# Graph convolution, then top-two mixture-of-experts feed-forward with a shared expert

A Trainium2 kernel in raw Bass, and a series of changes to it. Each change is traced through the code, then its result is given.

The kernel first works through 64 graphs in groups of four, and gpsimd scatters each token's row, with its weight and its destination index, into `routed` at a slot chosen by expert. Once a table built on dve is ready, 72 tiles of 256 rows run as a software pipeline: sp loads a tile into one of four `rows` slots, pe transposes it and multiplies by its expert's weights, act and dve form the hidden values and `y`, and gpsimd scatters `y` into `parts`. In each tile step `tx`, `t0`, `t1` and `t2` are four consecutive tiles, newest first, so tile t is `tx` in step t and `t2` in step t+3. A last phase adds the two routed parts to `x2` and stores the result. Counting semaphores order all engines and DMAs; most compute counters rise by one per tile, and each DMA adds 16.

## The inputs

The reference program's inputs, by name, type and shape:

~~~text
x: float32 [64, 128, 128]
adj: float32 [64, 128, 128]
L0_gnn_weight: float32 [128, 128]
L0_gnn_bias: float32 [128]
L0_ffn_Wr: float32 [128, 8]
L0_ffn_W1s: float32 [128, 512]
L0_ffn_b1s: float32 [512]
L0_ffn_W2s: float32 [512, 128]
L0_ffn_b2s: float32 [128]
L0_ffn_W1p: float32 [8, 128, 512]
L0_ffn_b1p: float32 [8, 512]
L0_ffn_W2p: float32 [8, 512, 128]
L0_ffn_b2p: float32 [8, 128]
~~~

## The kernel

This version passes the check below. Parts that the changes do not touch are left out, as marked.

~~~python
from contextlib import ExitStack
import concourse.bass as bass
from concourse import mybir
ACT = mybir.ActivationFunctionType
ALU = mybir.AluOpType
AX = mybir.AxisListType
F32 = mybir.dt.float32
F16 = mybir.dt.float16
I32 = mybir.dt.int32
U32 = mybir.dt.uint32
GRAPHS, NODES, D = 64, 128, 128
F, EXPERTS, RANKS = 512, 8, 2
TOKENS = GRAPHS * NODES
J = 4
GROUPS = GRAPHS // J
GT = J * NODES
C = F // 128
EPS = 1e-5
TILE = 256
TILES = RANKS * TOKENS // TILE + EXPERTS
REGION = TOKENS + TILE
SPARE = EXPERTS * REGION
SPARE_TILES = EXPERTS
PADS = EXPERTS + SPARE_TILES
ROW = D + 2
SHARED = EXPERTS
WSPAN = 4 * F
XS, WS, HS = 4096.0, 256.0, 64.0
BS = 1024.0
class Group:
    def __init__(self, k, u):
        self.half = k + u // 2
        self.slot = u % 2
        self.number = self.half * 2 + self.slot
        self.done = self.number + 1
class Tile:
    def __init__(self, k, v):
        self.quarter, self.slot4 = k + v // 4, v % 4
        self.half, self.slot = k * 2 + v // 2, v % 2
        self.number = k * 4 + v
        self.done = self.number + 1
def waiter(eng):
    def wait(sem, value):
        if not (isinstance(value, int) and value <= 0):
            eng.wait_ge(sem, value)
    return wait
def build(nc, x, adj, gw, gb, wr, w1s, b1s, w2s, b2s, w1p, b1p, w2p, b2p, out):
    routed = nc.dram_tensor("routed_rows", (SPARE + SPARE_TILES * TILE, ROW), F32, kind="Internal").ap()
    parts = nc.dram_tensor("routed_parts", (RANKS * TOKENS + PADS * TILE, D), F32, kind="Internal").ap()
    with ExitStack() as ctx:
        def sb(name, shape, dt=F32):
            return ctx.enter_context(nc.sbuf_tensor(name, shape, dt))
        def sem(name):
            return ctx.enter_context(nc.semaphore(name))
        banks = ctx.enter_context(nc.psum_tensor("banks", [128, 8, 512], F32))
# ... lines 56 to 66 left out
        wg = sb("wg", [128, D])
        w16 = sb("w16", [128, (EXPERTS + 1) * WSPAN], F16)
        wr16 = sb("wr16", [128, 2, EXPERTS], F16)
        b2_rows, b2 = sb("b2_rows", [EXPERTS + 1, D]), sb("b2", [128, EXPERTS + 1])
# ... lines 71 to 95 left out
        place_of = sb("place_of", [128, RANKS, J, EXPERTS])
        slots = sb("slots", [128, 2, RANKS, J], I32)
        gap, gap_s, odds, den = (sb(n, [128, J]) for n in ("gap", "gap_s", "odds", "den"))
        h = sb("h", [128, 2, 512])
        h16 = sb("h16", [128, 2, 2, C, 512], F16)
        yT = sb("yT", [128, 2, 512])
        pad = sb("pad", [128, PADS, 2, ROW])
        counts = sb("counts", [1, EXPERTS])
        tiles_i, tiles_f = sb("tiles_i", [1, 2, EXPERTS], I32), sb("tiles_f", [1, EXPERTS])
        tiles_end = sb("tiles_end", [1, 4, EXPERTS])
        pad_f = sb("pad_f", [1, EXPERTS])
        pad_at = sb("pad_at", [1, EXPERTS], I32)
        tile_no = sb("tile_no", [1, TILES])
        past = sb("past", [1, TILES, EXPERTS])
        past_tiles = sb("past_tiles", [1, TILES, EXPERTS])
        tile_e, tile_before = sb("tile_e", [1, TILES]), sb("tile_before", [1, TILES])
        tile_off, tile_row_f = sb("tile_off", [1, TILES]), sb("tile_row_f", [1, TILES])
        tile_row, tile_w, tile_b = (sb(n, [1, TILES], I32) for n in ("tile_row", "tile_w", "tile_b"))
        rows = sb("rows", [128, 4, 2, ROW])
        y = sb("y", [128, 2, 2, D])
        part_t = sb("part_t", [128, 2, RANKS, 8, D])
        sum_t = sb("sum_t", [128, 2, 8, D])
        row16 = row[:, :, :, :, :].bitcast(F16)
        row32 = row[:, :, :, :, :].bitcast(I32)
        rows16 = rows[:, :, :, :].bitcast(F16)
        rows32 = rows[:, :, :, :].bitcast(I32)
        pad32 = pad[:, :, :, :].bitcast(I32)
        bank_z = banks[:, 0, :].rearrange("p (j n) -> p j n", j=J)
        bank_g = banks[:, 1, :].rearrange("p (j n) -> p j n", j=J)
        bank_x = banks[:, 2, :].bitcast(F16).rearrange("p (a n) -> p a n", a=2)
        bank_l = banks[:, 3, :]
        logits = bank_l[:, 0:J * EXPERTS].rearrange("p (j e) -> p j e", j=J)
        before = bank_l[:, 64:64 + J * EXPERTS].rearrange("p (j e) -> p j e", j=J)
        bank_y, bank_r = banks[:, 6, :], banks[:, 7, :]
        s_const_in = sem("const_loaded")
        s_w_in = [sem(f"w_loaded{n}") for n in range(2)]
        s_x_in = [sem(f"x_loaded{n}") for n in range(2)]
        s_adj_in = [sem(f"adj_loaded{n}") for n in range(2)]
        s_scattered = [sem(f"rows_scattered{n}") for n in range(2)]
        s_spare, s_padded = sem("spare_written"), sem("padding_written")
        s_rows_in = [sem(f"rows_loaded{n}") for n in range(4)]
        s_y_out = [sem(f"y_scattered{n}") for n in range(2)]
        s_part_in = [sem(f"parts_loaded{n}") for n in range(2)]
        s_out = [sem(f"out_stored{n}") for n in range(2)]
        s_apart = sem("waits_apart")
        (s_zero, s_cpool, s_cdve, s_shift, s_w1sum, s_w1hi, s_w1lo, s_w2hi, s_w2lo, s_wr_shift, s_wrsum,
         s_wr_hi, s_wr_lo, s_gb_scaled, s_gb_hi, s_gb_lo, s_b2_turned, s_b2) = (sem(n) for n in (
             "zeroed", "pool_constants", "dve_constants", "w1_shift", "w1_sum", "w1_high", "w1_low", "w2_high",
             "w2_low", "wr_shift_s", "wr_sum", "wr_high", "wr_low", "gb_scaled", "gb_high", "gb_low", "b2_turned", "b2_ready"))
        (s_adj_turned, s_adjT, s_z, s_zT, s_g, s_x2, s_stats1, s_mom1, s_veps1, s_rstd1, s_xn, s_stats2, s_mom2,
         s_veps2, s_rstd2, s_xs, s_hi, s_lo, s_dup, s_dest, s_x_turned, s_xT, s_logits, s_top, s_top_at, s_pick_no,
         s_picks, s_both, s_before, s_seen_now, s_seen, s_place, s_place_of, s_slots, s_gap, s_gap_s, s_odds,
         s_den, s_w_first, s_w_second) = (sem(n) for n in (
             "adj_turned", "adjT_ready", "z_done", "zT_ready", "graph_done", "x2_ready", "stats1_done",
             "moments1", "var1_eps", "rstd1_ready", "xn_ready", "stats2_done", "moments2", "var2_eps",
             "rstd2_ready", "xs_ready", "x_high", "x_low", "row_copied", "dest_ready", "x_turned", "xT_ready",
             "logits_done", "top_values", "top_indices", "pick_numbers", "picks_ready", "both_ready",
             "before_done", "seen_now_s", "seen_ready", "place_ready", "place_of_ready", "slots_ready", "gap_s0",
             "gap_scaled", "odds_ready", "den_ready", "weight_first", "weight_second"))
        s_up, s_gelu, s_hhi, s_hlo = sem("up_done"), sem("gelu_done"), sem("h_high"), sem("h_low")
        s_down, s_yT, s_y_turned, s_y = sem("down_done"), sem("yT_ready"), sem("y_turned"), sem("y_ready")
        s_counts, s_table, s_chain = sem("counts_done"), sem("table_ready"), sem("table_steps")
        (t_x_turned, t_xT, t_up, t_gelu, t_hhi, t_hlo, t_down, t_yT, t_y_turned, t_y) = (sem(n) for n in (
            "tile_x_turned", "tile_xT", "tile_up", "tile_gelu", "tile_h_high", "tile_h_low", "tile_down",
            "tile_yT", "tile_y_turned", "tile_y"))
        s_part_sum, s_sum = sem("part_sum"), sem("sum_ready")
        def w16_at(base, layer, part, c):
            start = base + (2 * layer + part) * F + c * 128
            if isinstance(start, int):
                return w16[:, start:start + 128]
            return w16[:, bass.ds(start, 128)]
        def wait_apart(eng, *waits):
            waits = [(s, v) for s, v in waits if not (isinstance(v, int) and v <= 0)]
            for s, v in waits:
                eng.wait_ge(s, v)
            if not all(isinstance(v, int) for s, v in waits):
                eng.sem_inc(s_apart, 1)
        PARTS = ((0, 0), (0, 1), (1, 0))
        block = ctx.enter_context(nc.Block())
        @block.sync
        def _(sp):
            wait = waiter(sp)
            sp.dma_start(wr_in[:, :], wr).then_inc(s_const_in, 16)
            sp.dma_start(wg[:, :], gw).then_inc(s_const_in, 16)
            for j in range(J):
                for p in (0, 32):
                    sp.dma_start(bias_f[p:p + 1, j * D:(j + 1) * D],
                                 gb.rearrange("(a n) -> a n", a=1)).then_inc(s_const_in, 16)
            sp.dma_start(b2_rows[0:EXPERTS, :], b2p).then_inc(s_const_in, 16)
            sp.dma_start(b2_rows[SHARED:SHARED + 1, :], b2s.rearrange("(a d) -> a d", a=1)).then_inc(s_const_in, 16)
            for n in range(EXPERTS + 1):
                wait(s_w1sum, n - 1)
                wait(s_w2hi, n - 1)
                wait(s_w2lo, n - 1)
                first, bias, second = (w1p[n], b1p[n], w2p[n]) if n < EXPERTS else (w1s, b1s, w2s)
                sp.dma_start(b_in[:, n % 2, :], bias.rearrange("(a n) -> a n", a=1)).then_inc(s_w_in[n % 2], 16)
                sp.dma_start(w_in[:, n % 2, 0, :], first).then_inc(s_w_in[n % 2], 16)
                sp.dma_start(w_in[:, n % 2, 1, :].rearrange("p (c d) -> p c d", c=C),
                             second.rearrange("(c p) d -> p c d", p=128)).then_inc(s_w_in[n % 2], 16)
            def load(g):
                wait(s_x2, g.number - 1)
                wait(s_adj_turned, g.number - 1)
                graphs = bass.ds(g.number * J, J)
                sp.dma_start(x_t[:, g.slot, :, :], x[graphs].rearrange("b n d -> n b d")).then_inc(s_x_in[g.slot], 16)
                sp.dma_start(adj_t[:, g.slot, :, :],
                             adj[graphs].rearrange("b n d -> n b d")).then_inc(s_adj_in[g.slot], 16)
            load(Group(0, 0))
            load(Group(0, 1))
            with sp.Fori(1, GROUPS // 2) as k:
                for u in range(2):
                    load(Group(k, u))
            sp.wait_ge(s_cpool, 1)
            sp.dma_start(routed[SPARE:SPARE + SPARE_TILES * TILE, :].rearrange("(n p a) r -> p n a r", p=128, a=2),
                         pad[:, EXPERTS:PADS, :, :]).then_inc(s_spare, 16)
            for n in range(2):
                sp.wait_ge(s_scattered[n], 16 * J * RANKS * GROUPS // 2)
            sp.wait_ge(s_table, 1)
            for e in range(EXPERTS):
                at = sp.value_load(pad_at[0:1, e:e + 1], min_val=0, max_val=SPARE - TILE)
                sp.dma_start(routed[bass.ds(at, TILE), :].rearrange("(p a) r -> p a r", a=2),
                             pad[:, e, :, :]).then_inc(s_padded, 16)
            sp.wait_ge(s_padded, 16 * EXPERTS)
            sp.wait_ge(s_spare, 16)
            def load_rows(t, col):
                wait_apart(sp, (t_y, t.number - 3))
                wait_apart(sp, (s_y_out[t.slot], (t.half - 1) * 32))
                at = sp.value_load(tile_row[0:1, col], min_val=0, max_val=SPARE + (SPARE_TILES - 1) * TILE)
                sp.dma_start(rows[:, t.slot4, :, :],
                             routed[bass.ds(at, TILE), :].rearrange("(p a) r -> p a r", a=2)).then_inc(
                                 s_rows_in[t.slot4], 16)
            for n in range(4):
                load_rows(Tile(0, n), slice(n, n + 1))
            with sp.Fori(1, TILES // 4) as k:
                for v in range(4):
                    t = Tile(k, v)
                    load_rows(t, bass.ds(t.number, 1))
            for n in range(2):
                sp.wait_ge(s_y_out[n], 32 * (TILES // 2))
            part_v = parts[0:RANKS * TOKENS, :].rearrange("(r p b) d -> p r b d", r=RANKS, p=128)
            def load_parts(b):
                wait(s_part_sum, b.number - 1)
                wait(s_sum, b.number - 1)
                for r in range(RANKS):
                    sp.dma_start(part_t[:, b.slot, r, :, :],
                                 part_v[:, r, bass.ds(b.number * 8, 8), :]).then_inc(s_part_in[b.slot], 16)
            load_parts(Group(0, 0))
            load_parts(Group(0, 1))
            with sp.Fori(1, GRAPHS // 16) as k:
                for u in range(2):
                    load_parts(Group(k, u))
            for n in range(2):
                sp.wait_ge(s_out[n], 16 * (GRAPHS // 16))
        def steps(eng, step):
            for i in range(4):
                step(Group(0, i), Group(0, i - 1) if i >= 1 else None, Group(0, i - 2) if i >= 2 else None)
            with eng.Fori(2, GROUPS // 2) as k:
                for u in range(2):
                    step(Group(k, u), Group(k, u - 1), Group(k, u - 2))
            for i in (GROUPS, GROUPS + 1):
                step(None, Group(0, i - 1) if i == GROUPS else None, Group(0, i - 2))
        def tile_steps(eng, step):
            def tiles(t):
                return [Tile(0, t - n) if 0 <= t - n < TILES else None for n in range(4)]
            for t in range(4):
                step(*tiles(t))
            with eng.Fori(1, TILES // 4) as k:
                for v in range(4):
                    step(*(Tile(k, v - n) for n in range(4)))
            for t in range(TILES, TILES + 3):
                step(*tiles(t))
        @block.gpsimd
        def _(pool):
# ... lines 268 to 298 left out
            def rstd(g, s_mom, mom, veps, s_veps, rstd_t, s_rstd, scale):
                wait_apart(pool, (s_mom, g.done))
                pool.tensor_scalar(veps[:, :], mom[:, :, 1], EPS, scale, ALU.add, ALU.mult).then_inc(s_veps, 1)
                wait(s_veps, g.done)
                pool.tensor_tensor(rstd_t[:, :], veps[:, :], half_power[:, :], ALU.pow).then_inc(s_rstd, 1)
            def weights(g):
                wait(s_top, g.done)
                pool.tensor_tensor(gap[:, :], top[:, :, 1], top[:, :, 0], ALU.subtract).then_inc(s_gap, 1)
                wait_apart(pool, (s_gap, g.done))
                pool.tensor_scalar(gap_s[:, :], gap[:, :], 1.0 / (XS * WS), None, ALU.mult).then_inc(s_gap_s, 1)
                wait(s_gap_s, g.done)
                pool.tensor_tensor(odds[:, :], euler[:, :], gap_s[:, :], ALU.pow).then_inc(s_odds, 1)
                wait_apart(pool, (s_odds, g.done))
                pool.tensor_scalar(den[:, :], odds[:, :], 1.0, None, ALU.add).then_inc(s_den, 1)
            def destinations(g):
                wait_apart(pool, (s_scattered[g.slot], g.half * (16 * J * RANKS)))
                if not (isinstance(g.number, int) and g.number < 2):
                    dest = row32[:, g.slot, :, :, D + 1]
                    pool.tensor_scalar(dest, dest, 2 * J, None, ALU.add).then_inc(s_dest, 1)
            def scatter(g, graphs):
                for j in graphs:
                    for r in range(RANKS):
                        pool.indirect_dma_start(
                            routed, bass.IndirectOffsetOnAxis(ap=slots[:, g.slot, r, j:j + 1], axis=0),
                            row[:, g.slot, j, r, :], None).then_inc(s_scattered[g.slot], 16)
            def step(g1, g2, g3):
                if g2:
                    rstd(g2, s_mom2, mom2, veps2, s_veps2, rstd2, s_rstd2, XS ** -2)
                if g1:
                    rstd(g1, s_mom1, mom1, veps1, s_veps1, rstd1, s_rstd1, 1.0)
                if g3:
                    wait_apart(pool, (s_slots, g3.done),
                               (s_lo, g3.done),
                               (s_dup, g3.done),
                               (s_w_second, g3.done),
                               (s_dest, g3.number - 1))
                    scatter(g3, range(J // 2))
                if g2:
                    destinations(g2)
                    weights(g2)
                if g3:
                    scatter(g3, range(J // 2, J))
            steps(pool, step)
            def tile_step(tx, t0, t1, t2):
                if t2:
                    wait_apart(pool, (t_y, t2.done))
                    for a in range(2):
                        pool.indirect_dma_start(
                            parts, bass.IndirectOffsetOnAxis(ap=rows32[:, t2.slot4, a, D + 1:D + 2], axis=0),
                            y[:, t2.slot, a, :], None).then_inc(s_y_out[t2.slot], 16)
            tile_steps(pool, tile_step)
            def add_parts(b):
                wait(s_part_in[b.slot], (b.half + 1) * 32)
                wait(s_out[b.slot], b.half * 16)
                pool.tensor_tensor(sum_t[:, b.slot, :, :], part_t[:, b.slot, 0, :, :], part_t[:, b.slot, 1, :, :],
                                   ALU.add).then_inc(s_part_sum, 1)
            add_parts(Group(0, 0))
            add_parts(Group(0, 1))
            with pool.Fori(1, GRAPHS // 16) as k:
                for u in range(2):
                    add_parts(Group(k, u))
        @block.scalar
        def _(act):
            wait = waiter(act)
# ... lines 363 to 368 left out
            for n in range(EXPERTS + 1):
                base = n * WSPAN
                act.wait_ge(s_w_in[n % 2], 48 * (n // 2 + 1))
                act.activation(w16[:, base + 2 * F:base + 3 * F], w_in[:, n % 2, 1, :], ACT.Copy,
                               scale=WS).then_inc(s_w2hi, 1)
                act.wait_ge(s_w1sum, n + 1)
                act.activation(w16[:, base:base + F], w_shift[:, :], ACT.Copy).then_inc(s_w1hi, 1)
            def step(g1, g2, g3):
                def gelu(c):
                    n = g3.number * C + c + 1
                    wait(s_up, n)
                    wait(s_hlo, n - 2)
                    act.activation(h[:, c % 2, :], banks[:, 4 + c % 2, :], ACT.Gelu,
                                   scale=1.0 / (XS * WS)).then_inc(s_gelu, 1)
                def high(c):
                    n = g3.number * C + c + 1
                    wait(s_gelu, n)
                    if c == 0:
                        wait(s_down, g3.number - 1)
                    act.activation(h16[:, g3.slot, 0, c, :], h[:, c % 2, :], ACT.Copy, scale=HS).then_inc(s_hhi, 1)
# ... lines 389 to 395 left out
                if g2:
                    wait(s_xs, g2.done)
                    wait(s_scattered[g2.slot], g2.half * (16 * J * RANKS))
                    act.activation(row16[:, g2.slot, :, 0, 0:D], xs[:, :, :], ACT.Copy, bias=XS).then_inc(s_hi, 1)
                if g3:
# ... lines 401 to 425 left out
            act.wait_ge(s_table, 1)
            def tile_step(tx, t0, t1, t2):
                if t0:
                    for u in range(2):
                        n = t0.number * 2 + u + 1
                        wait(t_up, n)
                        wait(t_hlo, n - 2)
                        act.activation(h[:, u, :], banks[:, 4 + u, :], ACT.Gelu, scale=1.0 / (XS * WS)).then_inc(t_gelu, 1)
                if t1:
                    wait(t_down, t1.done)
                    wait(t_y_turned, t1.number - 1)
                    at = act.value_load(tile_b[0:1, bass.ds(t1.number, 1)], min_val=0, max_val=EXPERTS - 1)
                    act.activation(yT[:, t1.slot, 0:TILE], banks[:, 6, 0:TILE], ACT.Identity,
                                   bias=b2[:, bass.ds(at, 1)], scale=1.0 / (HS * WS)).then_inc(t_yT, 1)
                if t0:
                    for u in range(2):
                        wait(t_gelu, t0.number * 2 + u + 1)
                        wait(t_down, t0.number - 1)
                        act.activation(h16[:, t0.slot, 0, u, :], h[:, u, :], ACT.Copy, scale=HS).then_inc(t_hhi, 1)
            tile_steps(act, tile_step)
            out_v = out.rearrange("b n d -> n b d")
            def store(b):
                wait(s_sum, b.done)
                act.dma_start(out_v[:, bass.ds(b.number * 8, 8), :], sum_t[:, b.slot, :, :]).then_inc(s_out[b.slot], 16)
            store(Group(0, 0))
            store(Group(0, 1))
# ... lines 452 to 455 left out
        def _(pe):
            wait = waiter(pe)
            pe.wait_ge(s_cpool, 1)
            pe.wait_ge(s_const_in, 16 * (4 + 2 * J))
            pe.matmul(banks[:, 2, 0:EXPERTS], minus_mean[:, :], wr_in[:, :], start=True, stop=True).then_inc(s_wr_shift, 1)
            pe.transpose(bank_l[:, 0:EXPERTS + 1], b2_rows[:, :], ident32[0:EXPERTS + 1, 0:EXPERTS + 1]).then_inc(
                s_b2_turned, 1)
            for n in range(EXPERTS + 1):
                pe.wait_ge(s_w_in[n % 2], 48 * (n // 2 + 1))
                wait(s_w1sum, n - 1)
                pe.matmul(banks[:, n % 2, :], minus_mean[:, :], w_in[:, n % 2, 0, :], start=True, stop=False)
                pe.matmul(banks[:, n % 2, :], plus_mean[:, :], b_in[:, n % 2, :], start=False, stop=True).then_inc(s_shift, 1)
            pe.wait_ge(s_w1sum, EXPERTS + 1)
            pe.wait_ge(s_w1lo, EXPERTS + 1)
# ... lines 470 to 476 left out
            def step(g1, g2, g3):
                def up(c):
                    n = g3.number * C + c + 1
                    wait(s_gelu, n - 2)
                    if c == 0:
                        wait(s_xT, g3.done)
                    for m, (a, b) in enumerate(PARTS):
                        mm = pe.matmul(banks[:, 4 + c % 2, :], w16_at(SHARED * WSPAN, 0, a, c), xT[:, g3.slot, b, :],
                                       start=m == 0, stop=m == 2)
                    mm.then_inc(s_up, 1)
                def down(c):
                    n = g3.number * C + c + 1
                    wait(s_hlo, n)
                    if c == 0:
                        wait(s_yT, g3.number)
                    for m, (a, b) in enumerate(PARTS):
                        mm = pe.matmul(bank_y, w16_at(SHARED * WSPAN, 1, a, c), h16[:, g3.slot, b, c, :],
                                       start=c == 0 and m == 0, stop=c == C - 1 and m == 2)
                    if c == C - 1:
                        mm.then_inc(s_down, 1)
                if g1:
                    wait(s_adj_in[g1.slot], (g1.half + 1) * 16)
                    wait(s_zT, g1.number)
                    for j in range(J):
# ... lines 501 to 546 left out
                if g2:
                    wait(s_both, g2.done)
                    wait(s_seen, g2.number)
                    pe.matmul(before, earlier[:, :], both[:, :, :], start=True, stop=False, skip_group_check=True)
                    pe.matmul(before, ones16[:, :],
                              seen[:, :].rearrange("p (a e) -> p a e", a=1).to_broadcast([128, J, EXPERTS]),
                              start=False, stop=False, skip_group_check=True)
                    for j in range(J - 1):
                        mm = pe.matmul(before[:, j + 1:J, :], ones16[:, :],
                                       both[:, j:j + 1, :].to_broadcast([128, J - 1 - j, EXPERTS]),
                                       start=False, stop=j == J - 2, skip_group_check=True)
                    mm.then_inc(s_before, 1)
                if g3:
# ... lines 560 to 565 left out
            steps(pe, step)
            pe.wait_ge(s_seen, GROUPS)
            pe.wait_ge(s_place, GROUPS)
            pe.matmul(bank_l[:, 0:EXPERTS], ones16[:, :], seen[:, :], start=True, stop=True).then_inc(s_counts, 1)
            pe.wait_ge(s_table, 1)
            pe.wait_ge(s_xT, GROUPS)
            pe.wait_ge(s_y, GROUPS)
            def turn_x(t):
                wait(s_rows_in[t.slot4], (t.quarter + 1) * 16)
                wait(t_xT, t.number)
                for a in range(2):
                    for b in range(2):
                        mm = pe.transpose(bank_x[:, b, a * 128:(a + 1) * 128],
                                          rows16[:, t.slot4, a, b * D:(b + 1) * D], ident16[:, :])
                mm.then_inc(t_x_turned, 1)
            def tile_step(tx, t0, t1, t2):
                def base(t):
                    return pe.value_load(tile_w[0:1, bass.ds(t.number, 1)], min_val=0,
                                         max_val=(EXPERTS - 1) * WSPAN)
                if t0:
                    at = base(t0)
                    wait(t_xT, t0.done)
                    for u in range(2):
                        wait(t_gelu, t0.number * 2 + u - 1)
                        for v in range(2):
                            for m, (a, b) in enumerate(PARTS):
                                mm = pe.matmul(banks[:, 4 + u, v * TILE:(v + 1) * TILE], w16_at(at, 0, a, 2 * u + v),
                                               xT[:, t0.slot, b, 0:TILE], start=m == 0, stop=m == 2)
                        mm.then_inc(t_up, 1)
                if tx:
                    turn_x(tx)
                if t1:
                    at = base(t1)
                    wait(t_yT, t1.number)
                    for u in range(2):
                        wait(t_hlo, t1.number * 2 + u + 1)
                        for v in range(2):
                            for m, (a, b) in enumerate(PARTS):
                                mm = pe.matmul(banks[:, 6, 0:TILE], w16_at(at, 1, a, 2 * u + v),
                                               h16[:, t1.slot, b, u, v * TILE:(v + 1) * TILE],
                                               start=u == 0 and v == 0 and m == 0, stop=u == 1 and v == 1 and m == 2)
                    mm.then_inc(t_down, 1)
                if t2:
                    wait(t_yT, t2.done)
                    wait(t_y, t2.number)
                    for a in range(2):
                        mm = pe.transpose(bank_r[:, a * D:(a + 1) * D], yT[:, t2.slot, a * 128:(a + 1) * 128],
                                          ident32[:, :])
                    mm.then_inc(t_y_turned, 1)
            tile_steps(pe, tile_step)
        @block.vector
        def _(dve):
            wait = waiter(dve)
            dve.wait_ge(s_const_in, 16 * (4 + 2 * J))
            dve.wait_ge(s_cpool, 1)
            for p in (0, 32):
                sc = dve.tensor_scalar(bias_f[p:p + 1, :], bias_f[p:p + 1, :], BS, None, ALU.mult)
            sc.then_inc(s_gb_scaled, 1)
            dve.wait_ge(s_gb_hi, 1)
            dve.tensor_tensor(bias_rows[32:33, :], bias_f[32:33, :], bias_rows[32:33, :], ALU.subtract).then_inc(s_gb_lo, 1)
            dve.wait_ge(s_wr_shift, 1)
            dve.scalar_tensor_tensor(out=wr_shift[:, :], in0=wr_in[:, :], scalar=WS, in1=banks[:, 2, 0:EXPERTS],
                                     op0=ALU.mult, op1=ALU.add).then_inc(s_wrsum, 1)
            dve.wait_ge(s_b2_turned, 1)
            dve.tensor_copy(b2[:, :], bank_l[:, 0:EXPERTS + 1]).then_inc(s_b2, 1)
            dve.wait_ge(s_wr_hi, 1)
            dve.tensor_tensor(wr16[:, 1, :], wr_shift[:, :], wr16[:, 0, :], ALU.subtract).then_inc(s_wr_lo, 1)
            for n in range(EXPERTS + 1):
# ... lines 634 to 637 left out
                dve.scalar_tensor_tensor(out=w_shift[:, :], in0=w_in[:, n % 2, 0, :], scalar=WS,
                                         in1=banks[:, n % 2, :], op0=ALU.mult, op1=ALU.add).then_inc(s_w1sum, 1)
                dve.wait_ge(s_w2hi, n + 1)
                dve.scalar_tensor_tensor(out=w16[:, base + 3 * F:base + 4 * F], in0=w_in[:, n % 2, 1, :], scalar=WS,
# ... lines 642 to 646 left out
            def graph(g):
                return x2[:, bass.ds(g.number * J, J), :]
            def moments(g, source, stats, s_stats, mom, s_mom):
                for j in range(J):
                    last = dve.bn_stats(stats[:, j, :], source(j))
                last.then_inc(s_stats, 1)
                wait_apart(dve, (s_stats, g.done))
                for j in range(J):
                    last = dve.bn_aggr(mom[:, j, :], stats[:, j, :])
                last.then_inc(s_mom, 1)
            def normalize(g, source, mom, rstd_t, to, s_to):
                for j in range(J):
                    last = dve.tensor_scalar(to[:, j, :], source(j), mom[:, j, 0:1], rstd_t[:, j:j + 1],
                                             ALU.subtract, ALU.mult)
                last.then_inc(s_to, 1)
            def step(g1, g2, g3):
                def low(c):
                    n = g3.number * C + c + 1
                    wait(s_hhi, n)
                    dve.scalar_tensor_tensor(out=h16[:, g3.slot, 1, c, :], in0=h[:, c % 2, :], scalar=HS,
                                             in1=h16[:, g3.slot, 0, c, :], op0=ALU.mult,
                                             op1=ALU.subtract).then_inc(s_hlo, 1)
# ... lines 669 to 672 left out
                if g1:
                    wait_apart(dve, (s_x_in[g1.slot], (g1.half + 1) * 16))
                    moments(g1, lambda j: x_t[:, g1.slot, j, :], stats1, s_stats1, mom1, s_mom1)
                if g2:
# ... lines 677 to 721 left out
                if g2:
                    wait(s_den, g2.done)
                    wait(s_scattered[g2.slot], g2.half * (16 * J * RANKS))
                    dve.reciprocal(row[:, g2.slot, :, 0, D], den[:, :]).then_inc(s_w_first, 1)
                    wait(s_both, g2.done)
# ... lines 727 to 729 left out
                    dve.tensor_tensor(row[:, g2.slot, :, 1, D], odds[:, :], row[:, g2.slot, :, 0, D],
                                      ALU.mult).then_inc(s_w_second, 1)
                if g3:
                    low(3)
# ... lines 734 to 752 left out
            def link(ins):
                links[0] += 1
                ins.then_inc(s_chain, 1)
                dve.wait_ge(s_chain, links[0])
# ... lines 757 to 759 left out
            link(dve.tensor_copy(pad_at[:, :], pad_f[:, :]))
            link(dve.tensor_scalar(tiles_i[:, 0, :], counts[:, :], TILE - 1.0, None, ALU.add))
            link(dve.tensor_scalar(tiles_i[:, 1, :], tiles_i[:, 0, :], TILE.bit_length() - 1, None,
                                   ALU.logical_shift_right))
            link(dve.tensor_copy(tiles_f[:, :], tiles_i[:, 1, :]))
# ... lines 765 to 773 left out
            link(dve.tensor_reduce(tile_e[:, :], past[:, :, :], AX.X, ALU.add))
            link(dve.tensor_tensor(past_tiles[:, :, :], past[:, :, :], over_e(tiles_f[:, :]), ALU.mult))
            link(dve.tensor_reduce(tile_before[:, :], past_tiles[:, :, :], AX.X, ALU.add))
            link(dve.tensor_tensor(tile_off[:, :], tile_no[:, :], tile_before[:, :], ALU.subtract))
            link(dve.tensor_scalar(tile_off[:, :], tile_off[:, :], float(TILE), None, ALU.mult))
            link(dve.scalar_tensor_tensor(out=tile_row_f[:, :], in0=tile_e[:, :], scalar=float(REGION),
                                          in1=tile_off[:, :], op0=ALU.mult, op1=ALU.add))
            link(dve.tensor_copy(tile_row[:, :], tile_row_f[:, :]))
            link(dve.tensor_scalar(tile_b[:, :], tile_e[:, :], EXPERTS - 1.0, None, ALU.min))
            dve.tensor_scalar(tile_w[:, :], tile_b[:, :], float(WSPAN), None, ALU.mult).then_inc(s_table, 1)
            def tile_step(tx, t0, t1, t2):
                if tx:
                    wait(t_x_turned, tx.done)
                    wait(t_up, (tx.number - 1) * 2)
                    dve.tensor_copy(xT[:, tx.slot, :, 0:TILE], bank_x[:, :, 0:TILE]).then_inc(t_xT, 1)
                if t2:
                    wait(t_y_turned, t2.done)
                    wait(s_y_out[t2.slot], t2.half * 32)
                    for a in range(2):
                        last = dve.tensor_scalar(y[:, t2.slot, a, :], bank_r[:, a * D:(a + 1) * D],
                                                 rows[:, t2.slot4, a, D:D + 1], None, ALU.mult)
                    last.then_inc(t_y, 1)
                if t0:
                    for u in range(2):
                        wait(t_hhi, t0.number * 2 + u + 1)
                        dve.scalar_tensor_tensor(out=h16[:, t0.slot, 1, u, :], in0=h[:, u, :], scalar=HS,
                                                 in1=h16[:, t0.slot, 0, u, :], op0=ALU.mult,
                                                 op1=ALU.subtract).then_inc(t_hlo, 1)
            tile_steps(dve, tile_step)
            def add_routed(b):
                wait(s_part_sum, b.done)
                dve.tensor_tensor(sum_t[:, b.slot, :, :], x2[:, bass.ds(b.number * 8, 8), :], sum_t[:, b.slot, :, :],
                                  ALU.add).then_inc(s_sum, 1)
            add_routed(Group(0, 0))
            add_routed(Group(0, 1))
            with dve.Fori(1, GRAPHS // 16) as k:
                for u in range(2):
                    add_routed(Group(k, u))
_INS = ["x", "adj", "L0_gnn_weight", "L0_gnn_bias", "L0_ffn_Wr", "L0_ffn_W1s", "L0_ffn_b1s", "L0_ffn_W2s",
        "L0_ffn_b2s", "L0_ffn_W1p", "L0_ffn_b1p", "L0_ffn_W2p", "L0_ffn_b2p"]
def kernel(**inputs):
# ... lines 815 to 820 left out
    for name in _INS:
        a = np.ascontiguousarray(inputs[name])
        arrays[f"in_{name}"] = a
        args.append(nc.dram_tensor(f"in_{name}", a.shape, mb.dt.from_np(a.dtype), kind="ExternalInput").ap())
    args.append(nc.dram_tensor("out_0", (GRAPHS, NODES, D), mb.dt.from_np(np.dtype("float32")),
                               kind="ExternalOutput").ap())
    build(nc, *args)
    r = run_bass_kernel_spmd(nc, [arrays], core_ids=[0])
    return r.results[0]["out_0"]
~~~

## The check

Each version is built for the chip and then run in the instruction-level simulator with its race detector on. The run must end, and the outputs must be finite and agree with the reference within bounds. A version can fail by a data race (a PSUM bank conflict among them), a semaphore race, a deadlock, NaN or inf, wrong values, a read of memory that it has not written, or a refusal by the build. The simulator fills memory that was never written with NaN and refuses most reads of bytes that still belong to an earlier tile.

## Change 1, to the kernel above

~~~diff
--- before.py
+++ after.py
@@ -37,7 +37,7 @@
     def __init__(self, k, v):
         self.quarter, self.slot4 = k + v // 4, v % 4
         self.half, self.slot = k * 2 + v // 2, v % 2
-        self.number = k * 4 + v
+        self.v, self.number = v, k * 4 + v
         self.done = self.number + 1
 def waiter(eng):
     def wait(sem, value):
@@ -112,6 +112,7 @@
         tile_off, tile_row_f = sb("tile_off", [1, TILES]), sb("tile_row_f", [1, TILES])
         tile_row, tile_w, tile_b = (sb(n, [1, TILES], I32) for n in ("tile_row", "tile_w", "tile_b"))
         rows = sb("rows", [128, 4, 2, ROW])
+        meta = sb("meta", [128, 4, 2, 2])
         y = sb("y", [128, 2, 2, D])
         part_t = sb("part_t", [128, 2, RANKS, 8, D])
         sum_t = sb("sum_t", [128, 2, 8, D])
@@ -119,6 +120,7 @@
         row32 = row[:, :, :, :, :].bitcast(I32)
         rows16 = rows[:, :, :, :].bitcast(F16)
         rows32 = rows[:, :, :, :].bitcast(I32)
+        meta32 = meta[:, :, :, :].bitcast(I32)
         pad32 = pad[:, :, :, :].bitcast(I32)
         bank_z = banks[:, 0, :].rearrange("p (j n) -> p j n", j=J)
         bank_g = banks[:, 1, :].rearrange("p (j n) -> p j n", j=J)
@@ -158,6 +160,7 @@
         (t_x_turned, t_xT, t_up, t_gelu, t_hhi, t_hlo, t_down, t_yT, t_y_turned, t_y) = (sem(n) for n in (
             "tile_x_turned", "tile_xT", "tile_up", "tile_gelu", "tile_h_high", "tile_h_low", "tile_down",
             "tile_yT", "tile_y_turned", "tile_y"))
+        t_meta = sem("tile_meta")
         s_part_sum, s_sum = sem("part_sum"), sem("sum_ready")
         def w16_at(base, layer, part, c):
             start = base + (2 * layer + part) * F + c * 128
@@ -340,11 +343,16 @@
                     scatter(g3, range(J // 2, J))
             steps(pool, step)
             def tile_step(tx, t0, t1, t2):
+                if tx:
+                    wait(s_rows_in[tx.slot4], (tx.quarter + 1) * 16)
+                    wait(s_y_out[tx.slot], (tx.half - 1) * 32)
+                    wait_apart(pool, (t_y, tx.number - 3))
+                    pool.tensor_copy(meta32[:, tx.slot4, :, :], rows32[:, tx.slot4, :, D:D + 2]).then_inc(t_meta, 1)
                 if t2:
                     wait_apart(pool, (t_y, t2.done))
                     for a in range(2):
                         pool.indirect_dma_start(
-                            parts, bass.IndirectOffsetOnAxis(ap=rows32[:, t2.slot4, a, D + 1:D + 2], axis=0),
+                            parts, bass.IndirectOffsetOnAxis(ap=meta32[:, t2.slot4, a, 1:2], axis=0),
                             y[:, t2.slot, a, :], None).then_inc(s_y_out[t2.slot], 16)
             tile_steps(pool, tile_step)
             def add_parts(b):
@@ -578,12 +586,15 @@
                         mm = pe.transpose(bank_x[:, b, a * 128:(a + 1) * 128],
                                           rows16[:, t.slot4, a, b * D:(b + 1) * D], ident16[:, :])
                 mm.then_inc(t_x_turned, 1)
+            bases = {}
+            def base(t, again):
+                if again or t.v not in bases:
+                    bases[t.v] = pe.value_load(tile_w[0:1, bass.ds(t.number, 1)], min_val=0,
+                                               max_val=(EXPERTS - 1) * WSPAN)
+                return bases[t.v]
             def tile_step(tx, t0, t1, t2):
-                def base(t):
-                    return pe.value_load(tile_w[0:1, bass.ds(t.number, 1)], min_val=0,
-                                         max_val=(EXPERTS - 1) * WSPAN)
                 if t0:
-                    at = base(t0)
+                    at = base(t0, True)
                     wait(t_xT, t0.done)
                     for u in range(2):
                         wait(t_gelu, t0.number * 2 + u - 1)
@@ -595,7 +606,7 @@
                 if tx:
                     turn_x(tx)
                 if t1:
-                    at = base(t1)
+                    at = base(t1, t1.v < -1 or t0 is None)
                     wait(t_yT, t1.number)
                     for u in range(2):
                         wait(t_hlo, t1.number * 2 + u + 1)
@@ -789,9 +800,10 @@
                 if t2:
                     wait(t_y_turned, t2.done)
                     wait(s_y_out[t2.slot], t2.half * 32)
+                    wait(t_meta, t2.done)
                     for a in range(2):
                         last = dve.tensor_scalar(y[:, t2.slot, a, :], bank_r[:, a * D:(a + 1) * D],
-                                                 rows[:, t2.slot4, a, D:D + 1], None, ALU.mult)
+                                                 meta[:, t2.slot4, a, 0:1], None, ALU.mult)
                     last.then_inc(t_y, 1)
                 if t0:
                     for u in range(2):
~~~

The change has pool copy each tile's weight and index columns from `rows` into `meta`, which the `y` scaling and the scatter then read, and lets pe reuse loaded `tile_w` bases. Two things are to be checked: whether every earlier reader of a `meta` slot is done before the `tensor_copy` refills it, and whether the value held in `bases` belongs to tile `t1` in every loop pass.

`pool.tensor_copy(meta32[:, tx.slot4, :, :], rows32[:, tx.slot4, :, D:D + 2])` for tile t refills the slot that tile t-4 held. That slot had two kinds of reader: dve's `meta[:, t2.slot4, a, 0:1]`, whose `t_y` increment for tile t-4 brings the count to t-3, and two scatters through `meta32[:, t2.slot4, a, 1:2]`, each adding 16 to `s_y_out`. Pool first waits for `t_y` at `tx.number - 3` and for `s_y_out[tx.slot]` at `(tx.half - 1) * 32`. Tile t-4 has half `tx.half - 2`, so that is the sum of all same-parity scatters through t-4. Pool has not issued the scatter of t-2 yet, so no later DMA can fill the count. Both kinds of reader are done. The copy's own read of `rows` is covered too: dve's `wait(t_meta, t2.done)` puts it before the `t_y` on which `load_rows` waits.

`base(t0, True)` loads in every step that has a `t0`. In a loop pass `t0.v` runs -1, 0, 1, 2 and `t1.v` runs -2, -1, 0, 1. Key -2 is reloaded by `t1.v < -1`; each other key was stored one step earlier in the same pass. The first four steps store 0 and 1 before reading them. At the end key 70 is absent and loads, and `t0 is None` reloads 71. Every `at` belongs to `t1`.

Verdict: it passes the check.

Result: the version passed the check.

## Change 2, on top of change 1

~~~diff
--- before.py
+++ after.py
@@ -220,8 +220,8 @@
             sp.wait_ge(s_padded, 16 * EXPERTS)
             sp.wait_ge(s_spare, 16)
             def load_rows(t, col):
-                wait_apart(sp, (t_y, t.number - 3))
-                wait_apart(sp, (s_y_out[t.slot], (t.half - 1) * 32))
+                wait_apart(sp, (t_x_turned, t.number - 3))
+                wait_apart(sp, (t_meta, t.number - 3))
                 at = sp.value_load(tile_row[0:1, col], min_val=0, max_val=SPARE + (SPARE_TILES - 1) * TILE)
                 sp.dma_start(rows[:, t.slot4, :, :],
                              routed[bass.ds(at, TILE), :].rearrange("(p a) r -> p a r", a=2)).then_inc(
~~~

The change makes `load_rows` wait on `t_x_turned` and `t_meta` at `t.number - 3` in place of `t_y` and `s_y_out`. Two things are to be checked: whether those two counts cover every reader of the `rows` slot that the DMA overwrites, and whether each wait on `s_rows_in` still identifies one tile's load now that sp can run further ahead.

In the tile steps of the version it starts from, two kinds of instruction read a `rows` slot: the four transposes of `rows16[:, t.slot4, a, b * D:(b + 1) * D]` in `turn_x`, and pool's `tensor_copy` from `rows32`. The `y` scaling and the scatter read `meta`. The load of tile t overwrites tile t-4, whose increments bring `t_x_turned` and `t_meta` to t-3, the value `t.number - 3`. `t_x_turned` rises on the last transpose only; the Trainium skill's page "TensorE: Matmul & The Clock Gate" states that matmuls complete in program order, so this covers all four. Both readers are finished before the DMA is issued.

`s_rows_in[slot4]` gains 16 per load, and both readers of tile t wait for `(quarter + 1) * 16`. The next load on that semaphore, for t+4, needs both counters at t+1, so both readers have passed that wait and load t has reached its full 16. One load per semaphore is in flight, and the count cannot mix two tiles. `xT`, `yT` and `y` keep their own waits on `t_up`, `t_y_turned` and `s_y_out`, so sp running ahead touches only `rows`.

Verdict: it passes the check.

Result: the version passed the check.

## Change 3, on top of change 2

~~~diff
--- before.py
+++ after.py
@@ -352,7 +352,7 @@
                     wait_apart(pool, (t_y, t2.done))
                     for a in range(2):
                         pool.indirect_dma_start(
-                            parts, bass.IndirectOffsetOnAxis(ap=meta32[:, t2.slot4, a, 1:2], axis=0),
+                            parts, bass.IndirectOffsetOnAxis(ap=rows32[:, t2.slot4, a, D + 1:D + 2], axis=0),
                             y[:, t2.slot, a, :], None).then_inc(s_y_out[t2.slot], 16)
             tile_steps(pool, tile_step)
             def add_parts(b):
~~~

The change makes the scatter into `parts` take its row indices from `rows32` instead of `meta32`, while the `y` scaling still reads `meta`. Two things are to be checked: whether the index columns of the `rows` slot stay tile `t2`'s until the indirect DMA has read them, and whether the weight in `meta` belongs to the same tile as those indices.

The scatter of tile t stands in pool's step t+3, behind `wait_apart(pool, (t_y, t2.done))`, and its offsets are now `rows32[:, t2.slot4, a, D + 1:D + 2]`. The slot's next writer is sp's load of tile t+4. In the version it starts from, `load_rows` waits there for `t_x_turned` and `t_meta` at t+1. Those counts are reached in step t, when `turn_x` and the `tensor_copy` have finished with tile t. The `s_y_out` of tile t, which would show the scatter finished, is waited for nowhere in `load_rows`.

On pool's side, the last wait on this slot's `s_rows_in` before the scatter is the one for tile t, at `(tx.quarter + 1) * 16`. The load of t+4 raises it by another 16, and no line orders that write against the scatter's read. The DMA can replace the indices while tile t is still in its up and down matmuls.

`meta` is refilled for t+4 only in pool's step t+4, after `t_y` has reached t+1, so the weight stays tile t's. The indices can be tile t+4's, and the chip would then send `y` to wrong rows of `parts`.

Verdict: it fails with a data race.

Result: the version failed with a data race.

~~~text
RaceCondition: Single-core race (core 0)
READ(rows) without proper synchronization with prior op WRITE(rows) that updates rows_loaded0 to 32, but this READ only waited on rows_loaded0 >= 16. The prior op is SDMA packets on HWDGE queue of SP (qSPDynamicHW) engines 0,1,2,3,4,5,6,7,8,9,10,11,12,13,14,15 (#84 on engine 0).
Prior Instruction I-354 :  SP DMACopy out=[dt.float32@rows_set:[[1040, 128], [1, 260]], R64[SP_bcreg0_lo:SP_bcreg0_hi]] in=[dt.float32@routed_rows_set:R[SP_tmp_352][[260, 128], [1, 260]], R64[SP_bcreg0_lo:SP_bcreg0_hi]] queue=qSPDynamicHW mode=Copy oob_is_err=True cce_op=AluOpType.bypass single_packet=False ant_dge_precooked=True  update:S[rows_loaded0]+=16
[cut]
~~~
